# A change to a kernel

A Trainium2 kernel in raw Bass. Each change is traced through the code before it is run; then its result is given, and at the end why.

## The inputs

From the reference program:

~~~python
kernel_name = 'mk_recurrent_d1_jaxref_r4_9e49bf'
~~~

The reference program's inputs, by name, type and shape:

~~~text
L0_attn_hidden_states: float32 [4, 512, 512]
L0_attn_slope_rate: float32 [16, 1, 1]
L0_attn_w_qkv: float32 [6144, 512]
L0_attn_w_gate: float32 [2048, 512]
L0_attn_w_out: float32 [512, 2048]
L0_attn_norm_w: float32 [2048]
L0_ffn_router_weight: float32 [64, 512]
L0_ffn_router_bias: float32 [64]
L0_ffn_expert_bias: float32 [64, 512]
~~~

## The kernel

This version passes the check below. Parts that the changes do not touch are left out, as marked.

~~~python
from contextlib import ExitStack
import concourse.bass as bass
from concourse import mybir
F32 = mybir.dt.float32
F32R = mybir.dt.float32r
ALU = mybir.AluOpType
ACT = mybir.ActivationFunctionType
AX = mybir.AxisListType
NB = 4
T = 512
H = 512
NH = 16
HD = 128
NE = 64
C = 128
NPAIR = NH // 2
CYC = 2 * NPAIR
SLOTS = 28
DQW = 2 * C
LN_EPS = 1e-5
RMS_EPS = 1e-6
WARM = 8
EARLY = 4
NXT = 4
X11, X21, X22, XT3, XT1, XT2, XT4 = range(7)
A11, A12, AS1, AS2, AS3, AS4, A22 = range(7)
PROD = {1: (A11, X11), 2: (A12, X21), 3: (AS4, X22), 4: (A22, XT4), 5: (AS1, XT1), 6: (AS2, XT2), 7: (AS3, XT3)}
GV, GQ0, GG, GQ1 = range(4)
def build(nc, x, wp, small, rw, eb, out):
    with ExitStack() as ctx:
        def sb(name, shape, dt=F32):
            return ctx.enter_context(nc.sbuf_tensor(name, shape, dt))
        def pb(name):
            return ctx.enter_context(nc.psum_tensor(name, [128, 512], F32))
        def sem(name):
            return ctx.enter_context(nc.semaphore(name))
        dxh = nc.dram_tensor("dxh", (128, 14, T), F32, kind="Internal").ap()
        dxl = nc.dram_tensor("dxl", (128, 14, T), F32, kind="Internal").ap()
        dgd = nc.dram_tensor("dgd", (NB, T, H), F32, kind="Internal").ap()
        XH = sb("XH", [128, 14, T], F32R)
        XL = sb("XL", [128, 14, T], F32R)
        WH = sb("WH", [128, 2, 7 * 256], F32R)
        WL = sb("WL", [128, 2, 7 * 256], F32R)
        STG = sb("STG", [128, 3, 1024])
        ST = sb("ST", [128, 1024])
        OH = sb("OH", [128, 1024], F32R)
        OL = sb("OL", [128, 1024], F32R)
        Y = sb("Y", [128, 2, 4, H])
        Q = sb("Q", [128, 2, T])
        K = sb("K", [128, 2, T])
        G = sb("G", [128, 2, 2, T])
        VT = sb("VT", [128, 2, 2, T])
        V = sb("V", [128, 2, 4, C])
        P = sb("P", [128, 2, T])
        KD = sb("KD", [128, 3 * C])
        KV = sb("KV", [128, 3, C])
        SQ = sb("SQ", [128, T])
        GH = sb("GH", [128, 2, 2, T], F32R)
        GL = sb("GL", [128, 2, 2, T], F32R)
        SS = sb("SS", [128, 2, T])
        DQ = sb("DQ", [128, NH, DQW])
        XR = sb("XR", [128, NXT, H])
        RX = sb("RX", [128, 4, 2, NE], F32R)
        EH = sb("EH", [128, H], F32R)
        EL = sb("EL", [128, H], F32R)
        LG = sb("LG", [128, T])
        WT = sb("WT", [128, 2, T], F32R)
        M8 = sb("M8", [128, 4, 8])
        SC = sb("SC", [128, 4, NE])
        mx = sb("mx", [128, 4])
# ... lines 71 to 74 left out
        ones = sb("ones", [128, 4])
        half_ = sb("half_", [128, 4])
        ik = sb("ik", [128, 1])
        SMALL = sb("SMALL", [128, 2 * NH + 1])
        SL, NW, RB = SMALL[:, 0:NH], SMALL[:, NH:2 * NH], SMALL[:, 2 * NH:2 * NH + 1]
        KE = sb("KE", [128, NH])
# ... lines 81 to 86 left out
        rr = sb("rr", [128, 2, 4])
        BA = pb("BA")
        BS = [pb("BS0"), pb("BS1")]
        BD = pb("BD")
        PS = pb("PS")
        PT = pb("PT")
        PO = pb("PO")
        PX = pb("PX")
# ... lines 95 to 98 left out
        def dsem(name):
            s = sem(name)
            count[s.name] = 0
            return s
# ... lines 103 to 116 left out
        def raw(e, f):
            prog[e].append(f)
        def op(e, f):
            s = done[e]
            count[s.name] += 1
            prog[e].append(lambda eng: f(eng).then_inc(s, 1))
            return s, count[s.name]
        def dma(s, f):
            count[s.name] += 16
            prog["sp"].append(lambda eng: f(eng).then_inc(s, 16))
            return s, count[s.name]
        def wait(e, *tokens):
            for t in tokens:
                if t and t[1] > waited[e].get(t[0].name, 0):
                    waited[e][t[0].name] = t[1]
                    prog[e].append(lambda eng, t=t: eng.wait_ge(t[0], t[1]))
        def f32(ap):
            return ap.bitcast(F32)
        def mm3(eng, o, ah, al, bh, bl_, first, last, skip=False):
            eng.matmul(o, ah, bh, start=first, stop=False, skip_group_check=skip)
            eng.matmul(o, ah, bl_, start=False, stop=False, skip_group_check=skip)
            return eng.matmul(o, al, bh, start=False, stop=last, skip_group_check=skip)
        def chunk(k):
            return slice(k * C, (k + 1) * C)
# ... lines 141 to 143 left out
        tk = {}
        def constants():
# ... lines 146 to 150 left out
            def pe(e):
                for _ in range(WARM):
                    i = e.matmul(PX[:, 0:128], zero[:, 0:128], zero[:, 0:128], start=True, stop=True)
                return i
# ... lines 155 to 175 left out
            tk["half"] = tk["ix"]
        def decays(lo, hi):
            wait("act", tk["sl"], tk["ix"])
            for h in range(lo, hi):
                a = op("act", lambda e, h=h: e.activation(DQ[:, h, :], ixq, ACT.Exp, scale=SL[:, h:h + 1]))
                tk["decay", h] = a
        def decays_masked(lo, hi):
            hs = slice(lo, hi)
            wait("pool", tk["decay", hi - 1])
            a = op("pool", lambda e: e.affine_select(
                out=DQ[:, hs, 0:C], in_=DQ[:, hs, 0:C], compare_op=ALU.is_ge, fill=0.0, base=0,
                pattern=[[0, hi - lo], [1, C]], channel_multiplier=-1))
            for h in range(lo, hi):
                tk["dq", h] = a
        def end_decays():
            tk["ke"] = op("act", lambda e: e.activation(KE[:, :], SL, ACT.Exp, scale=ik[:, 0:1]))
            wait("act", tk["sv"])
            op("act", lambda e: e.activation(sv[:, :], sv[:, :], ACT.Silu))
        def keep_warm(*tokens):
            wait("pe", *tokens)
            def pe(e):
                for _ in range(WARM):
                    i = e.matmul(BD[:, 0:128], zero[:, 0:128], zero[:, 0:128], start=True, stop=True)
                return i
            op("pe", pe)
        def clear(i, token):
            wait("pe", token)
            tk["bs_free", i] = op("pe", lambda e: e.matmul(BS[i][:, :], zero[:, 0:128], zero, start=True, stop=True))
        def small_load():
            tk["sl"] = tk["nw"] = tk["rb"] = dma(s_sm, lambda e: e.dma_start(SMALL[:, :], small))
        RW = LG[:, 0:4 * NE].rearrange("p (a e) -> p a e", a=4)
        EB = SQ
        def router_loads():
            tk["rw"] = dma(s_rw, lambda e: e.dma_start(RW, rw))
            for k in range(2):
                tk["eb"] = dma(s_eb, lambda e, k=k: e.dma_start(EB[k * NE:(k + 1) * NE, :], eb))
        def router_parts():
            wait("dve", tk["rw"], tk["eb"])
            op("dve", lambda e: e.tensor_copy(RX[:, :, 0, :], RW))
            a = op("dve", lambda e: e.tensor_copy(EH[:, :], EB[:, :]))
            wait("dve", a)
            op("dve", lambda e: e.tensor_tensor(RX[:, :, 1, :], RW, f32(RX[:, :, 0, :]), ALU.subtract))
            tk["router"] = op("dve", lambda e: e.tensor_tensor(EL[:, :], EB[:, :], f32(EH[:, :]), ALU.subtract))
        xr_free = [None] * NXT
        xr_next = [0]
        def x_tile(b, t, *more):
            k = xr_next[0] % NXT
            xr_next[0] += 1
            wait("sp", xr_free[k], *more)
            return XR[:, k, :], dma(s_x[k], lambda e: e.dma_start(XR[:, k, :], x[b, t * 128:(t + 1) * 128, :])), k
        def x_stats(h, t, tiles):
# ... lines 227 to 236 left out
            tk["rs"] = tk["rs", h, t] = op("pool", lambda e: e.tensor_tensor(
                rs[:, h, t, :], ve[:, 0, :], half_[:, 0:2], ALU.pow))
        def normed(h, t, i, dst, src):
            return op("dve", lambda e: e.tensor_scalar(dst, src, mv[:, h, t, i, 0:1], rs[:, h, t, i:i + 1],
                                                       ALU.subtract, ALU.mult))
        def x_norm(h, t, tiles):
            (a0, tok0, _), (a1, tok1, _) = tiles
            wait("dve", tk["rs", h, t], tok0)
            a = op("dve", lambda e: e.scalar_tensor_tensor(nb[:, t:t + 1], mv[:, h, t, 1, 0:1], -1.0,
                                                           rs[:, h, t, 1:2], ALU.mult, ALU.mult))
            n0 = normed(h, t, 0, a0, a0)
            wait("act", a, tok1, tk["rs", h, t])
            n1 = op("act", lambda e: e.activation(a1, a1, ACT.Identity, bias=nb[:, t:t + 1],
                                                  scale=rs[:, h, t, 1:2]))
            tk["xn", h, t] = (n0, n1)
        def first_stats(b, ts, tiles):
            u = ts[0] // 2
            made = []
            for i, t in enumerate(ts):
                wait("dve", tiles[t][1])
                made.append(op("dve", lambda e, i=i, t=t: e.bn_stats(st6[:, 2 * u + i, :], tiles[t][0])))
            for i, t in enumerate(ts):
                wait("dve", made[i])
                a = op("dve", lambda e, i=i, t=t: e.bn_aggr(mv[:, 0, t, b, :], st6[:, 2 * u + i, :]))
            wait("dve", a, tk.get(("ve_read", u)))
            s = slice(ts[0], ts[1] + 1)
            a = op("dve", lambda e: e.tensor_scalar(ve[:, u, :], mv[:, 0, s, b, 1], LN_EPS, None, ALU.add))
            wait("pool", a, tk["half"])
            tk["rs"] = tk["ve_read", u] = a = op("pool", lambda e: e.tensor_tensor(
                rs[:, 0, s, b], ve[:, u, :], half_[:, 0:2], ALU.pow))
            for t in ts:
                tk["rs", 0, t, b] = a
        def first_norm0(t, tile):
            wait("dve", tk["rs", 0, t, 0])
            return normed(0, t, 0, tile[0], tile[0])
        def first_norm1(ts, tiles):
            s = slice(ts[0], ts[1] + 1)
            wait("dve", tk["rs", 0, ts[0], 1])
            a = op("dve", lambda e: e.scalar_tensor_tensor(nb[:, s], mv[:, 0, s, 1, 0], -1.0, rs[:, 0, s, 1],
                                                           ALU.mult, ALU.mult))
            wait("act", a, tk["rs", 0, ts[0], 1])
            for t in ts:
                ap, tok, k = tiles[t]
                wait("act", tok)
                tk["n1", t] = op("act", lambda e, t=t, ap=ap: e.activation(
                    ap, ap, ACT.Identity, bias=nb[:, t:t + 1], scale=rs[:, 0, t, 1:2]))
        def first_turn(tile, bank, *tokens):
            wait("pe", tk["ident"], *tokens)
            def pe(e):
                for kt in range(4):
                    m = e.transpose(bank[:, kt * 128:(kt + 1) * 128], tile[0][:, kt * 128:(kt + 1) * 128], ident[:, :])
                return m
            d = op("pe", pe)
            if tile[2] is not None:
                xr_free[tile[2]] = d
            return d
        def first_a(t, bank, d):
            s = slice(t * 128, (t + 1) * 128)
            a = bank[:, :].rearrange("p (k n) -> p k n", k=4)
            wait("act", d)
            ha = op("act", lambda e: e.activation(XH[:, 0:4, s], a, ACT.Copy))
            tk["ca", t] = op("act", lambda e: e.activation(
                Y[:, 0, t, :].rearrange("p (k n) -> p k n", k=4), a, ACT.Copy))
            wait("dve", tk["ca", t])
            tk["xa", 0, t] = op("dve", lambda e: e.tensor_tensor(XL[:, 0:4, s], a, f32(XH[:, 0:4, s]), ALU.subtract))
        def first_blocks(t, t0, t1, bank, more, *tokens):
            wait("pe", tk["n1", t], tk["neg"], *tokens)
            a, b = t0[t][0], t1[t][0]
            def pe(e):
                for k in range(2):
                    e.transpose(bank[:, chunk(k)], b[:, chunk(2 + k)], ident[:, :])
                for o, pos, sub in ((bank[:, 256:512], b[:, 256:512], b), (more[:, 0:256], b, a)):
                    for k in range(2):
                        e.matmul(o[:, chunk(k)], pos[:, chunk(k)], ident[:, :], start=True, stop=False)
                        m = e.matmul(o[:, chunk(k)], sub[:, chunk(k)], neg, start=False, stop=True)
                return m
            tk["d1", t] = d = op("pe", pe)
            xr_free[t1[t][2]] = d
        mixes = tuple(a.rearrange("p (k n) -> p k n", k=4) for a in (
            K[:, 0, :], K[:, 1, :], V[:, 0, :, :].rearrange("p k n -> p (k n)"),
            V[:, 1, :, :].rearrange("p k n -> p (k n)")))
        def first_views(t, bank, more):
            return (slice(t * 128, (t + 1) * 128), bank[:, :].rearrange("p (k n) -> p k n", k=4),
                    more[:, 0:256].rearrange("p (k n) -> p k n", k=2), mixes[t])
        def first_mix(t, bank, more):
            s, b, m, tt = first_views(t, bank, more)
            at_ = Y[:, 0, t, :].rearrange("p (k n) -> p k n", k=4)
            wait("dve", tk["d1", t], tk["ca", t])
            a = op("dve", lambda e: e.tensor_tensor(tt[:, 0:2, :], b[:, 2:4, :], at_[:, 0:2, :], ALU.add))
            wait("dve", a)
            wait("act", a)
            a = op("dve", lambda e: e.tensor_tensor(tt[:, 2:4, :], at_[:, 2:4, :], tt[:, 0:2, :], ALU.subtract))
            tk["hb", t] = op("act", lambda e: e.activation(XH[:, 4:8, s], b, ACT.Copy))
            tk["hm", t] = op("act", lambda e: e.activation(XH[:, 8:10, s], m, ACT.Copy))
            wait("act", a)
            tk["ht", t] = op("act", lambda e: e.activation(XH[:, 10:14, s], tt, ACT.Copy))
        def first_low(t, bank, more):
            s, b, m, tt = first_views(t, bank, more)
            wait("dve", tk["hm", t])
            tk["xb0", t] = op("dve", lambda e: e.tensor_tensor(XL[:, 4:8, s], b, f32(XH[:, 4:8, s]), ALU.subtract))
            tk["xm0", t] = op("dve", lambda e: e.tensor_tensor(XL[:, 8:10, s], m, f32(XH[:, 8:10, s]), ALU.subtract))
            en = "pool" if t < 3 else "dve"
            wait(en, tk["ht", t])
            tk["xt", 0, t] = op(en, lambda e: e.tensor_tensor(XL[:, 10:14, s], tt, f32(XH[:, 10:14, s]), ALU.subtract))
        def first_tokens(xb):
            for t in range(4):
                if xb < 2:
                    yield tk["xa", 0, t]
                elif xb in (X22, XT3):
                    yield tk["xb0", t]
                elif xb == XT1:
                    yield tk["xm0", t]
                else:
                    yield tk["xt", 0, t]
        def kind(g):
            c, k = divmod(g, 4)
            return (GV, GQ0, GQ1, GG)[k] if c == CYC - 1 else k
        stg_free = [None, None, None]
        def w_load(n):
            c, k = divmod(n, 5)
            wait("sp", *(stg_free[n % 3] or ()))
            tk["stg", n] = dma(s_stg[n % 3], lambda e: e.dma_start(
                STG[:, n % 3, :], wp[c % NPAIR, kind(4 * c + k) if k < 4 else k]))
        def w_sums(g):
            c, k = divmod(g, 4)
            n = 5 * c + k
            src = STG[:, n % 3, :]
            a11, a12, a21, a22 = (src[:, i * 256:(i + 1) * 256] for i in range(4))
            s1, s2, s3, s4 = (ST[:, i * 256:(i + 1) * 256] for i in range(4))
            wait("pool", tk["stg", n], tk.get("st_h"), tk.get("st_l"))
            a = op("pool", lambda e: e.tensor_tensor(s1, a21, a22, ALU.add))
            op("pool", lambda e: e.tensor_tensor(s3, a11, a21, ALU.subtract))
            wait("pool", a)
            a = op("pool", lambda e: e.tensor_tensor(s2, s1, a11, ALU.subtract))
            tk["s3", g] = a
            wait("pool", a)
            tk["s4", g] = op("pool", lambda e: e.tensor_tensor(s4, a12, s2, ALU.subtract))
        W_PARTS = [(0, 2, "stg", 0, 2), (2, 5, "s3", 0, 3), (5, 6, "s4", 3, 4), (6, 7, "stg", 3, 4)]
        def w_parts(g, which):
            c, k = divmod(g, 4)
            n = 5 * c + k
            u = g % 2
            for i in which:
                b0, b1, of, s0, s1 = W_PARTS[i]
                dst = slice(b0 * 256, b1 * 256)
                src = (STG[:, n % 3, :] if of == "stg" else ST)[:, s0 * 256:s1 * 256]
                old = [tk.get(("prod", g - 2, q)) for q, (wb, _) in PROD.items() if b0 <= wb < b1]
                wait("act", tk["stg", n] if of == "stg" else tk[of, g], *old)
                a = op("act", lambda e, dst=dst, src=src: e.activation(WH[:, u, dst], src, ACT.Copy))
                if of != "stg":
                    tk["st_h"] = a
                wait("pool", a)
                a = op("pool", lambda e, dst=dst, src=src: e.tensor_tensor(
                    WL[:, u, dst], src, f32(WH[:, u, dst]), ALU.subtract))
                if of != "stg":
                    tk["st_l"] = a
                for b in range(b0, b1):
                    tk["w", g, b] = a
                if i == 3:
                    stg_free[n % 3] = (a,)
                    if n + 3 < 5 * CYC:
                        w_load(n + 3)
        def o_parts(c):
            n = 5 * c + 4
            src = STG[:, n % 3, :]
            wait("act", tk["stg", n], tk.get(("y", c - 1, 0, 3)), tk.get(("y", c - 1, 1, 3)))
            a = op("act", lambda e: e.activation(OH[:, :], src, ACT.Copy))
            wait("pool", a)
            tk["o", c] = a = op("pool", lambda e: e.tensor_tensor(OL[:, :], src, f32(OH[:, :]), ALU.subtract))
            stg_free[n % 3] = (a,)
            if n + 3 < 5 * CYC:
                w_load(n + 3)
# ... lines 409 to 433 left out
            def pe(e):
                for kt in range(2):
                    w = slice(wb * 256 + kt * 128, wb * 256 + (kt + 1) * 128)
                    i = mm3(e, bank[:, :], WH[:, u, w], WL[:, u, w], XH[:, 2 * xb + kt, :], XL[:, 2 * xb + kt, :],
                            first and kt == 0, q in (2, 3, 4) and kt == 1, True)
                return i
# ... lines 440 to 464 left out
        def keep_u2(g, chain, d):
            dst = place(g, 0, 1)
            wait("act", d, *place_free(g, 0, 1))
            tk["u2", g] = op("act", lambda e: e.activation(dst, chain[:, :], ACT.Copy))
        def q_at(c, r, b):
            return STG[:, 2, b * T:(b + 1) * T] if c == CYC - 1 and r else Q[:, b, :]
        def k_at(c, r, b):
            return ST[:, b * T:(b + 1) * T] if c == CYC - 1 and r else K[:, b, :]
        def place(g, o, b):
            k = kind(g)
            if k == GV:
                return VT[:, o, b, :]
            if k == GG:
                return G[:, o, b, :]
            return (k_at if o else q_at)(g // 4, int(k == GQ1), b)
        def place_free(g, o, b):
            k = kind(g)
            if k == GV:
                return (tk.get(("vt_read", o, b)),)
            if k == GG:
                return (tk.get(("g_read", o, b), ()),)
            if k == GQ1 and g // 4 == CYC - 1:
                return (tk["st_h"], tk["st_l"]) if o else stg_free[2]
            return tk.get(("k_read" if o else "q_read", b), ())
# ... lines 489 to 504 left out
        def v_turn(c, r, b):
            wait("pe", tk["vt", c, r, b], tk["ident"], *tk.get("pt", ()))
            def pe(e):
                for t in range(4):
                    m = e.transpose(PT[:, chunk(t)], VT[:, r, b, chunk(t)], ident[:, :])
                return m
            d = op("pe", pe)
            tk["vt_read", r, b] = d
            wait("act", d, tk.get(("v_read", b)), *tk.pop(("v_first", b), ()))
            a = op("act", lambda e: e.activation(V[:, b, :, :], PT[:, :].rearrange("p (t n) -> p t n", t=4), ACT.Copy))
            tk["v", c, r, b] = a
            tk["pt"] = (a,)
# ... lines 517 to 520 left out
            def pe(e):
                for k in range(4):
                    m = e.matmul(PS[:, chunk(k)], kk[:, chunk(k)], q[:, chunk(k)], start=(k == 0), stop=True,
                                 skip_group_check=True)
                return m
# ... lines 526 to 533 left out
        def k_turn(c, r, b):
            h = 2 * (c % NPAIR) + r
            kk = k_at(c, r, b)
            wait("pe", tk["k", c, r, b], tk["ident"], *tk.get("pt", ()))
            def pe(e):
                for i in range(3):
                    m = e.transpose(PT[:, chunk(i)], kk[:, chunk(i)], ident[:, :])
                return m
# ... lines 542 to 549 left out
            def pe(e):
                for i in range(3):
                    m = e.matmul(PT[:, chunk(i)], KD[:, chunk(i)], V[:, b, i, :], start=True, stop=True)
                return m
# ... lines 554 to 563 left out
        def inter(c, r, b):
# ... lines 565 to 567 left out
            def pe(e):
                for k in (1, 2, 3):
                    m = e.matmul(PO[:, chunk(k)], KV[:, k - 1, :], q[:, chunk(k)], start=(k == 1), stop=False,
                                 skip_group_check=True)
                return m
            tk["inter"] = d = op("pe", pe)
            tk["q_read", b] = (d,)
            wait("dve", d)
            o = PO[:, C:4 * C].rearrange("p (k m) -> p k m", k=3)
            tk["scaled"] = op("dve", lambda e: e.tensor_tensor(
                o, o, DQ[:, h, C:2 * C].unsqueeze(1).to_broadcast([128, 3, C]), ALU.mult))
        def intra(c, r, b):
            wait("pe", tk["scaled"], tk["p", b], tk["v", c, r, b])
            def pe(e):
                for k in range(4):
                    m = e.matmul(PO[:, chunk(k)], V[:, b, k, :], P[:, b, chunk(k)], start=False, stop=True,
                                 skip_group_check=True)
                return m
            tk["out", c, r, b] = d = op("pe", pe)
            tk["p_read", b] = d
            tk["v_read", b] = d
        def save(c, r, b):
            wait("act", tk["out", c, r, b], tk["vt_read", r, b])
            tk["kept", r, b] = op("act", lambda e: e.activation(VT[:, r, b, :], PO[:, :], ACT.Copy))
            squares(c, r, b)
        def squares(c, r, b):
            late = c == CYC - 1 and r
            dst = LG if late and b else SQ
            wait("act", tk["out", c, r, b], tk["lg_read"] if late and b else tk.get("sq_read"))
            q = op("act", lambda e: e.activation(dst[:, :], PO[:, :], ACT.Square))
            tk["po"] = (q,)
            if late:
                tk["sq", b] = q
                return
            wait("pool", q)
            if c % NPAIR == 0 and r == 0:
                wait("pool", tk.get(("rms", b)))
                a = op("pool", lambda e: e.tensor_copy(SS[:, b, :], SQ[:, :]))
            else:
                wait("pool", tk["ss", b])
                a = op("pool", lambda e: e.tensor_tensor(SS[:, b, :], SS[:, b, :], SQ[:, :], ALU.add))
            tk["ss", b] = tk["sq_read"] = a
        def gate(c, r, b):
            late = c == CYC - 1 and not r
            gf = G[:, r, b, :]
            o = VT[:, r, b, :] if late else PO[:, :]
            h = 2 * (c % NPAIR) + r
            wait("dve", tk["kept", r, b] if late else tk["out", c, r, b], tk["g", c, r, b], tk["nw"])
            tk["gf", r, b] = op("dve", lambda e: e.scalar_tensor_tensor(gf, o, NW[:, h:h + 1], gf,
                                                                        ALU.mult, ALU.mult))
        def gate_high(c, r, b):
            wait("act", tk["gf", r, b])
            if c + 1 < CYC or r:
                squares(c, r, b)
            wait("act", tk.get(("y", c - 1, b, 3)))
            tk["gh", r, b] = op("act", lambda e: e.activation(GH[:, r, b, :], G[:, r, b, :], ACT.Copy))
        def gate_low(c, r, b):
            wait("dve", tk["gh", r, b])
            tk["gl", r, b] = tk["g_read", r, b] = op("dve", lambda e: e.tensor_tensor(
                GL[:, r, b, :], G[:, r, b, :], f32(GH[:, r, b, :]), ALU.subtract))
        def ypart(c, b, t, bank=None):
            bank, free = bank or (PX, tk.get("px", ()))
            wait("pe", tk["gl", 0, b], tk["gl", 1, b], tk["o", c], *free)
            def pe(e):
                s = slice(t * 128, (t + 1) * 128)
                for r in range(2):
                    o = slice(r * 512, (r + 1) * 512)
                    i = mm3(e, bank[:, :], GH[:, r, b, s], GL[:, r, b, s], OH[:, o], OL[:, o], r == 0, r == 1)
                return i
# ... lines 637 to 646 left out
            if bank is PX:
                tk["px"] = (a,)
        def seed(b, t, bank, *free):
            wait("act", tk["ya", b, t], *free)
            tk["seeded", b, t] = op("act", lambda e: e.activation(bank[:, :], Y[:, b, t, :], ACT.Copy))
        def seed_after(b, t, bank, key):
            seed(b, t, bank, tk[key])
        def ypart_half(c, r, b, t, bank):
            wait("pe", tk["gl", r, b], tk["o", c], tk["seeded", b, t])
            s, o = slice(t * 128, (t + 1) * 128), slice(r * 512, (r + 1) * 512)
            tk["yl", b, t] = op("pe", lambda e: mm3(e, bank[:, :], GH[:, r, b, s], GL[:, r, b, s], OH[:, o], OL[:, o],
                                                    False, r == 1, True))
        L = LG[:, 0:4 * NE].rearrange("p (t e) -> p t e", t=4)
        def dve_chain(f):
            a = op("dve", f)
            wait("dve", a)
            return a
        def ffn_logits(h, b):
            wait("pe", tk["router"], *tk.get("px", ()))
            if h:
                wait("pe", *[tk["xb", i] for i in range(7)])
            else:
                wait("pe", *first_tokens(X11), *first_tokens(X22), *first_tokens(XT1))
            terms = [(0, 0), (1, 1), (2, 2), (3, 3)] if b == 0 else [(0, 0), (0, 8), (1, 1), (1, 9), (2, 4), (3, 5)]
            def pe(e):
                for n, (kt, i) in enumerate(terms):
                    w = RX[:, kt, :, :].rearrange("p k e -> p (k e)")
                    e.matmul(PX[:, :], w, XH[:, i, :], start=(n == 0), stop=False)
                    m = e.matmul(PX[:, :], w, XL[:, i, :], start=False, stop=(n == len(terms) - 1))
                return m
            d = op("pe", pe)
            wait("act", d, tk["rb"], tk.get("lg_read"), tk["router"])
            tk["lg"] = op("act", lambda e: e.activation(LG[:, :], PX[:, :], ACT.Identity, bias=RB[:, 0:1]))
            tk["px"] = (tk["lg"],)
        def ffn_exp(b):
            wait("pe", tk["lg"], *tk.get("px", ()))
            def pe(e):
                for t in range(4):
                    m = e.transpose(PX[:, t * 128:(t + 1) * 128], LG[:, t * 128:(t + 1) * 128], ident[:, :])
                return m
            d = op("pe", pe)
            src = PX[:, :].rearrange("p (t k e) -> p t k e", t=4, k=2)
            wait("dve", d)
            dve_chain(lambda e: e.tensor_copy(SC[:, :, :], src[:, :, 0, :]))
            tk["px"] = (dve_chain(lambda e: e.tensor_tensor(SC[:, :, :], SC[:, :, :], src[:, :, 1, :], ALU.add)),)
            dve_chain(lambda e: e.tensor_reduce(mx[:, :], SC[:, :, :], AX.X, ALU.max))
            a = op("dve", lambda e: e.tensor_tensor(L, SC[:, :, :], mx[:, :].unsqueeze(2).to_broadcast([128, 4, NE]),
                                                    ALU.subtract))
            wait("act", a)
            tk["le"] = op("act", lambda e: e.activation(L, L, ACT.Exp))
        def ffn_scores(b):
            wait("dve", tk["le"])
            dve_chain(lambda e: e.tensor_reduce(zs[:, :], L, AX.X, ALU.add))
            dve_chain(lambda e: e.reciprocal(rz[:, :], zs[:, :]))
            dve_chain(lambda e: e.tensor_tensor(SC[:, :, :], L, rz[:, :].unsqueeze(2).to_broadcast([128, 4, NE]),
                                                ALU.mult))
            for t in range(4):
                a = op("dve", lambda e, t=t: e.max(M8[:, t, :], SC[:, t, :]))
            wait("dve", a)
            for t in range(4):
                a = op("dve", lambda e, t=t: e.match_replace(L[:, t, :], M8[:, t, :], SC[:, t, :], 0.0))
            tk["l"] = a
        def ffn_weights(b):
            wait("dve", tk["l"], tk.get(("sw_read", b)))
            op("dve", lambda e: e.tensor_reduce(sw[:, b, :], M8[:, :, :], AX.X, ALU.add))
            dve_chain(lambda e: e.tensor_tensor(SC[:, :, :], SC[:, :, :], L, ALU.subtract))
            wx = LG[:, :].rearrange("p (t k e) -> p t k e", t=4, k=2)
            dve_chain(lambda e: e.tensor_copy(wx[:, :, 0, :].bitcast(F32R), SC[:, :, :]))
            tk["wx"] = op("dve", lambda e: e.tensor_tensor(wx[:, :, 1, :], SC[:, :, :], wx[:, :, 0, :], ALU.subtract))
        def ffn_turn(b):
            wait("pe", tk["wx"], *tk.get("px", ()))
            def pe(e):
                for t in range(4):
                    s = slice(t * 128, (t + 1) * 128)
                    m = e.transpose(PX[:, s], LG[:, s], ident[:, :])
                return m
            d = op("pe", pe)
            tk["lg_read"] = d
            wait("act", d, tk.get(("wt_read", b)))
            tk["wt", b] = op("act", lambda e: e.activation(WT[:, b, :], PX[:, :], ACT.Copy))
            tk["px"] = (tk["wt", b],)
        def rms(b):
            tk["px"] = (rms_in(b, PX, 0, tk.get("px", ())),)
        def rms_in(b, bank, at_, free, more=None):
            wait("pe", tk["ss", b], *free)
            if more is not None:
                wait("pe", tk["sq", b])
            parts = [SS[:, b, :]] + ([] if more is None else [more[:, :]])
            def pe(e):
                for t in range(4):
                    for i, a in enumerate(parts):
                        m = e.matmul(bank[:, at_ + t * 4:at_ + (t + 1) * 4], a[:, t * 128:(t + 1) * 128], ones[:, :],
                                     start=(i == 0), stop=(i + 1 == len(parts)))
                return m
            d = op("pe", pe)
            tk["rms", b] = d
            src = bank[:, at_:at_ + 16].rearrange("p (t n) -> p t n", t=4)[:, :, 0]
            wait("dve", d, tk.get("rr_made"))
            a = op("dve", lambda e: e.tensor_scalar(sv[:, :], src, 1.0 / (NH * HD), RMS_EPS, ALU.mult, ALU.add))
            wait("pool", a, *[tk.get(("y_read", b, t)) for t in range(4)])
            tk["rr", b] = tk["rr_made"] = op("pool", lambda e: e.tensor_tensor(rr[:, b, :], sv[:, :], half_[:, :], ALU.pow))
            return a
        g_tiles = {}
        def g_tile_load(h, b, t):
            tile = x_tile(2 * h + b, t)
            g_tiles[h, b, t] = tile, xr_next[0] % NXT
            xr_next[0] += 1
        def g_make(h, b, t):
            (ap, tok, k), kg = g_tiles.pop((h, b, t))
            dst = XR[:, kg, :]
            wait("dve", tok, xr_free[kg])
            n = normed(h, t, b, dst, ap)
# ... lines 759 to 761 left out
            def pe(e):
                e.matmul(PX[:, :], w, EH[:, :], start=True, stop=False)
                return e.matmul(PX[:, :], w, EL[:, :], start=False, stop=True)
# ... lines 765 to 773 left out
            xr_free[kg] = tk["gd", h, b, t] = dma(s_gs[kg], lambda e: e.dma_start(
                dgd[2 * h + b, t * 128:(t + 1) * 128, :], dst))
        def g_load(h, b, t, ap, s, *free):
            wait("sp", tk["gd", h, b, t], *free)
            return dma(s, lambda e: e.dma_start(ap, dgd[2 * h + b, t * 128:(t + 1) * 128, :]))
        def final(h, b, t, xt, gt, s):
            (xa, xtok), (ga, gtok) = xt, gt
            wait("dve", gtok, tk["rr", b], tk["ya", b, t])
            a = op("dve", lambda e: e.scalar_tensor_tensor(ga, Y[:, b, t, :], rr[:, b, t:t + 1], ga,
                                                           ALU.mult, ALU.mult))
            tk["y_read", b, t] = a
            wait("pool", a, xtok)
            a = op("pool", lambda e: e.tensor_tensor(xa, xa, ga, ALU.add))
            wait("sp", a)
            return a, dma(s, lambda e: e.dma_start(out[2 * h + b, t * 128:(t + 1) * 128, :], xa))
        def final_last(b, t, bank, xt, gt, s, en):
            (xa, xtok), (ga, gtok) = xt, gt
            wait("dve", gtok, tk["rr", b], tk["yl", b, t])
            tk["y_read", b, t] = a = op("dve", lambda e: e.scalar_tensor_tensor(
                ga, bank[:, :], rr[:, b, t:t + 1], ga, ALU.mult, ALU.mult))
            wait(en, a, xtok)
            a = op(en, lambda e: e.tensor_tensor(xa, xa, ga, ALU.add))
            wait("sp", a)
            return dma(s, lambda e: e.dma_start(out[2 + b, t * 128:(t + 1) * 128, :], xa))
        U = XR[:, 2:4, :].rearrange("p a n -> p (a n)")[:, 0:7 * C].rearrange("p (k n) -> p k n", k=7)
        UH = WT[:, :, :].rearrange("p a n -> p (a n)")[:, 0:7 * C].rearrange("p (k n) -> p k n", k=7)
        def x_second(t):
            assert xr_next[0] % NXT == 0
            load_tiles(1, t)
            xr_next[0] += 2
        def x_second_stats(t):
            x_stats(1, t, tile_of[1, t])
        def x_second_norm(t):
            x_norm(1, t, tile_of[1, t])
        def unit_turn(t, kk):
            tiles = tile_of[1, t]
            wait("pe", tk["ident"], *tk["xn", 1, t], *tk.get("px", ()))
            def pe(e):
                for i, (b, kt) in enumerate(((0, kk), (0, kk + 2), (1, kk + 2), (1, kk))):
                    m = e.transpose(PX[:, chunk(i)], tiles[b][0][:, chunk(kt)], ident[:, :])
                return m
# ... lines 815 to 822 left out
        def unit_sub(o, x_, y_):
            return op("dve", lambda e: e.tensor_tensor(U[:, o, :], x_, y_, ALU.subtract))
        def unit_mix(t, kk):
            wait("dve", tk["ua"])
            a = unit_sub(XT1, U[:, XT3, :], U[:, X11, :])
            wait("dve", a)
            tk["um"] = unit_sub(XT2, U[:, X22, :], U[:, XT1, :])
        def unit_more(t, kk):
            wait("dve", tk["um"])
            unit_sub(XT3, U[:, XT2, :], U[:, X11, :])
            tk["um"] = unit_sub(XT4, U[:, X21, :], U[:, XT2, :])
        def unit_high(t, kk):
            wait("act", tk["um"], tk.get("uh_free"), tk["wt_read", 0], tk["wt_read", 1])
            tk["uh"] = op("act", lambda e: e.activation(UH, U, ACT.Copy))
        def unit_low(t, kk):
            wait("dve", tk["uh"])
            a = op("dve", lambda e: e.tensor_tensor(U.bitcast(F32R), U, f32(UH), ALU.subtract))
            s = slice(t * 128, (t + 1) * 128)
            wait("sp", tk["uh"], a)
            dma(s_us, lambda e: e.dma_start(dxh[:, kk::2, s], f32(UH)))
            d = dma(s_us, lambda e: e.dma_start(dxl[:, kk::2, s], U))
            xr_free[2] = xr_free[3] = tk["uh_free"] = tk["us"] = d
        def x_block(i, free):
            s = slice(2 * i, 2 * i + 2)
            wait("sp", tk["us"], free)
            dma(s_xb[i], lambda e: e.dma_start(f32(XH[:, s, :]), dxh[:, s, :]))
            tk["xb", i] = dma(s_xb[i], lambda e: e.dma_start(f32(XL[:, s, :]), dxl[:, s, :]))
        at = {}
        def plan(s, f, *a):
            at.setdefault(s, []).append((f, a))
        def inserts(s):
            for f, a in at.pop(s, ()):
                f(*a)
        later = []
        def flush():
            while later:
                f, a = later.pop(0)
                f(*a)
        def heads_of(c, base):
            steps = (k_turn, scores, states, inter, intra, gate, gate_high, gate_low)
            for r, s in ((0, base + 7), (1, base + 21)):
                for b, o in ((0, (7, 7, 9, 11, 13, 13, 14, 15)), (1, (11, 10, 13, 15, 17, 17, 18, 19))):
                    for f, k in zip(steps, o):
                        plan(s + k, f, c, r, b)
            for s, r, b in ((9, 0, 0), (11, 0, 1), (21, 1, 0), (25, 1, 1)):
                plan(base + s, v_turn, c, r, b)
            for b, ss in (((0, (38, 40, 42, 44)), (1, (46, 48, 50, 52))) if c + 2 < CYC else
                          ((0, (38, 39, 40, 41)), (1, (42, 43, 44, 45)))):
                for t, s in enumerate(ss):
                    plan(base + s, ypart, c, b, t)
# ... lines 873 to 892 left out
        tails = {}
        def tail_load(i, free, xa, ga):
            b, t = divmod(i, 4)
            f = free()
            wait("sp", *f)
            xt = dma(s_tx[i], lambda e: e.dma_start(xa, x[2 + b, t * 128:(t + 1) * 128, :]))
            tails[i] = (xa, xt), (ga, g_load(1, b, t, ga, s_tg[i]))
        tile_of = {}
        def load_tiles(h, t):
            tile_of[h, t] = [x_tile(2 * h + i, t) for i in range(2)]
        for c in range(CYC):
            b0 = SLOTS * c
            plan(b0 + (27 if c + 1 < CYC else 18), o_parts, c)
            for k in range(4):
                g = 4 * c + k
                if g + 2 < 4 * CYC:
                    s = SLOTS * c + 7 * k + (k == 0)
                    plan(s + 2, w_sums, g + 2)
                    plan(s + 3, w_parts, g + 2, (0,))
                    plan(s + 4, w_parts, g + 2, (1,))
                    plan(s + 7 - (k == 0), w_parts, g + 2, (2, 3))
        for c in range(CYC):
            (heads_of if c + 1 < CYC else last_heads)(c, SLOTS * c)
        for h in range(2):
            for b in range(2):
                base = SLOTS * ((NPAIR + 1) * h + b)
                for s, f, *a in ((27, ffn_logits, h, b), (29, ffn_exp, b), (31, ffn_scores, b), (33, ffn_weights, b),
                                 (35, ffn_turn, b)):
                    plan(base + s, f, *a)
                if h == 0:
                    lo, hi = (EARLY, 10) if b == 0 else (10, NH)
                    plan(base + 29, decays, lo, hi)
                    plan(base + 31, decays_masked, lo, hi)
                base += 2 * SLOTS
                for t, s in enumerate((27, 29, 32, 35)):
                    plan(base + s - 5, g_tile_load, h, b, t)
                    plan(base + s, g_make, h, b, t)
        plan(2, router_loads)
        plan(12, router_parts)
        for t, (load, stats, norm, s0, s1) in enumerate(((121, 124, 126, 131, 145), (147, 150, 153, 159, 173),
                                                         (174, 176, 178, 181, 189), (190, 192, 194, 201, 207))):
            plan(load, x_second, t)
            plan(stats, x_second_stats, t)
            plan(norm, x_second_norm, t)
            for kk, s in enumerate((s0, s1)):
                for i, f in enumerate((unit_turn, unit_mix, unit_more, unit_high, unit_low)):
                    plan(s + i, f, t, kk)
        fin = {}
        def final_load(b, t):
            xt = x_tile(b, t)
            k = xr_next[0] % NXT
            xr_next[0] += 1
            fin[b, t] = (*xt, XR[:, k, :], g_load(0, b, t, XR[:, k, :], s_gl[k], xr_free[k]), k)
        def final_first(b, t):
            xa, xtok, k, ga, gtok, kg = fin[b, t]
            xr_free[kg], xr_free[k] = final(0, b, t, (xa, xtok), (ga, gtok), s_out[k])
        base = SLOTS * NPAIR
        plan(base + 11, rms, 0)
        plan(base + 15, rms, 1)
        for i, (b, t) in enumerate((b, t) for b in range(2) for t in range(4)):
            plan(base + 13 + 3 * i, final_load, b, t)
            plan(base + 17 + 3 * i, final_first, b, t)
        t0 = [(G[:, t // 2, t % 2, :], dma(s_xs[t], lambda e, t=t: e.dma_start(
            G[:, t // 2, t % 2, :], x[0, t * 128:(t + 1) * 128, :])), None) for t in range(4)]
        small_load()
        t1 = [x_tile(1, t) for t in range(4)]
        for n in range(3):
            w_load(n)
        constants()
        first_stats(0, (0, 1), t0)
        first_stats(0, (2, 3), t0)
        d0 = []
        banks0 = (PS, PT, PO, PX)
        for t in range(4):
            n = first_norm0(t, t0[t])
            d0.append(first_turn(t0[t], banks0[t], n, tk["warm"]))
        decays(0, EARLY)
        end_decays()
        decays_masked(0, EARLY)
        keep_warm()
        first_stats(1, (0, 1), t1)
        first_a(0, PS, d0[0])
        first_a(1, PT, d0[1])
        w_parts(0, (0,))
        first_norm1((0, 1), t1)
        first_stats(1, (2, 3), t1)
        first_a(2, PO, d0[2])
        first_a(3, PX, d0[3])
        w_sums(0)
        first_norm1((2, 3), t1)
        pairs = ((BD, BS[1]), (PS, BS[0]), (PT, PX), (PO, BS[1]))
        free = ((), (tk["xa", 0, 0],), (tk["xa", 0, 1], tk["xa", 0, 3]), (tk["xa", 0, 2],))
        for t in range(3):
            first_blocks(t, t0, t1, *pairs[t], *free[t])
        first_mix(0, *pairs[0])
        w_parts(0, (1,))
        first_mix(1, *pairs[1])
        first_low(0, *pairs[0])
        first_blocks(3, t0, t1, *pairs[3], *free[3], tk["xm0", 0])
        first_mix(2, *pairs[2])
        first_low(1, *pairs[1])
        clear(0, tk["xm0", 1])
        product(0, 1)
        first_mix(3, *pairs[3])
        first_low(2, *pairs[2])
        first_low(3, *pairs[3])
        product(0, 2)
        clear(1, tk["xm0", 3])
        w_parts(0, (2, 3))
        w_parts(1, (0,))
        w_sums(1)
        w_parts(1, (1, 2, 3))
        tk["bd_free"], tk["ps"], tk["pt"], tk["po"], tk["px"] = (
            (tk["xb0", 0],), (tk["xb0", 1],), (tk["xb0", 2],), (tk["xb0", 3],), (tk["xm0", 2],))
        for b in range(2):
            tk["k_read", b] = (tk["xt", 0, b],)
            tk["v_first", b] = (tk["xt", 0, 2 + b],)
            for o in range(2):
                tk["g_read", o, b] = tk["d1", 3]
        for g in range(4 * CYC):
            c, k = divmod(g, 4)
            s = SLOTS * c + 7 * k
            h = c // NPAIR
            last = g + 1 == 4 * CYC
            for i, (n, q) in enumerate(((g, 6), (g, 5), (g, 2), (g, 7), (g + 1, 1), (g, 4), (g, 3))):
                if (n == g or not last) and ("prod", n, q) not in tk:
                    product(n, q)
                if i == 4:
                    flush()
                inserts(s + i)
                if i == (1 if kind(g) in (GQ0, GQ1) else 0):
                    flush()
        base = SLOTS * (CYC - 1)
        c = CYC - 1
        tail_load(5, lambda: stg_free[1], STG[:, 1, 0:T], STG[:, 1, T:2 * T])
        tail_load(6, lambda: (*tk["k_read", 0], *tk["k_read", 1]), ST[:, 0:T], ST[:, T:2 * T])
        tail_load(7, lambda: (*tk["q_read", 0], tk["p_read", 0]), STG[:, 2, 0:T], P[:, 0, :])
        banks = (PX, BS[0], BA, PS, BS[1], BD, PO, PX)
        ends = []
        def halves(r, b, ts):
            for t in ts:
                ypart_half(c, r, b, t, banks[4 * b + t])
        def finals(i, en):
            ends.append(final_last(*divmod(i, 4), banks[i], *tails[i], s_to[i], en))
        seed(1, 0, BS[1], tk["bs_free", 1])
        inter(c, 1, 1)
        flush()
        seed(1, 1, BD, *tk["bd_free"])
        gate_low(c, 1, 0)
        rms_in(0, PT, 0, tk["pt"], SQ)
        halves(0, 0, (0, 1))
        intra(c, 1, 1)
        halves(0, 0, (2, 3))
        gate(c, 0, 1)
        gate_high(c, 0, 1)
        gate(c, 1, 1)
        gate_low(c, 0, 1)
        gate_high(c, 1, 1)
        gate_low(c, 1, 1)
        seed(1, 2, PO, *tk["po"])
        halves(1, 0, range(4))
        rms_in(1, PT, 16, (tk["rr", 0],), LG)
        finals(0, "pool")
        seed(1, 3, PX, tk["y_read", 0, 0])
        finals(1, "dve")
        halves(0, 1, range(4))
        finals(2, "pool")
        finals(3, "dve")
        halves(1, 1, range(4))
        finals(4, "pool")
        finals(5, "dve")
        finals(6, "pool")
        finals(7, "dve")
        assert not at, at.keys()
        wait("sp", *ends)
        for i in range(NXT):
            if count[s_out[i].name]:
                wait("sp", (s_out[i], count[s_out[i].name]))
        with nc.Block() as block:
            @block.tensor
            def _(eng):
                for f in prog["pe"]:
                    f(eng)
            @block.scalar
            def _(eng):
                for f in prog["act"]:
                    f(eng)
            @block.vector
            def _(eng):
                for f in prog["dve"]:
                    f(eng)
            @block.gpsimd
            def _(eng):
                for f in prog["pool"]:
                    f(eng)
            @block.sync
            def _(eng):
                for f in prog["sp"]:
                    f(eng)
def layout(a):
    import numpy as np
    def tiles(w):
        return w.T.reshape(4, 128, w.shape[0]).transpose(1, 0, 2).reshape(128, -1)
# ... lines 1096 to 1106 left out
    return {
        "x": np.asarray(a["L0_attn_hidden_states"]),
        "wp": wp,
        "small": np.concatenate([np.tile(np.asarray(a["L0_attn_slope_rate"]).reshape(1, NH), (128, 1)),
# ... lines 1111 to 1115 left out
def kernel(**inputs):
# ... lines 1117 to 1121 left out
    for name, a in layout(inputs).items():
        arrays[f"in_{name}"] = a = np.ascontiguousarray(a)
        args.append(nc.dram_tensor(f"in_{name}", a.shape, mybir.dt.from_np(a.dtype), kind="ExternalInput").ap())
    out = nc.dram_tensor("out_0", (NB, T, H), F32, kind="ExternalOutput").ap()
# ... lines 1126 to 1129 left out
~~~

## The check

Each version is built for the chip and then run in the instruction-level simulator with its race detector on. The run must end, and the outputs must be finite and agree with the reference within bounds. A version can fail by a data race, a semaphore race, a deadlock, NaN or inf, wrong values, a read of memory that it has not written, or a refusal by the build. The simulator fills memory that was never written with NaN and refuses most reads of bytes that still belong to an earlier tile. The race detector takes semaphore waits and drains, with what follows from them, as order. Queue order serves between TensorE's matmuls and transposes, except in the row-tile case below; on another engine it does not order a compute instruction's write after an earlier compute instruction's read, whatever the distance. It also counts as data races, when nothing orders them, two engines on one PSUM bank and 32-partition quadrant, reads included; two matmuls from different row tiles of one tiling mode into one bank and quadrant; and two Pool instructions in which different Q7 cores both read or both write the same 16 partitions, the cores being counted from each operand's start partition. A wait on an engine's compute instruction covers its earlier compute instructions. Most reads of SBUF or PSUM bytes last written under another tensor's name are refused, padding included.

## Change 1, to the kernel above

~~~diff
--- before.py
+++ after.py
@@ -591,14 +591,9 @@
             tk["kept", r, b] = op("act", lambda e: e.activation(VT[:, r, b, :], PO[:, :], ACT.Copy))
             squares(c, r, b)
         def squares(c, r, b):
-            late = c == CYC - 1 and r
-            dst = LG if late and b else SQ
-            wait("act", tk["out", c, r, b], tk["lg_read"] if late and b else tk.get("sq_read"))
-            q = op("act", lambda e: e.activation(dst[:, :], PO[:, :], ACT.Square))
+            wait("act", tk["out", c, r, b], tk.get("sq_read"))
+            q = op("act", lambda e: e.activation(SQ[:, :], PO[:, :], ACT.Square))
             tk["po"] = (q,)
-            if late:
-                tk["sq", b] = q
-                return
             wait("pool", q)
             if c % NPAIR == 0 and r == 0:
                 wait("pool", tk.get(("rms", b)))
@@ -678,7 +673,7 @@
             wait("act", d, tk["rb"], tk.get("lg_read"), tk["router"])
             tk["lg"] = op("act", lambda e: e.activation(LG[:, :], PX[:, :], ACT.Identity, bias=RB[:, 0:1]))
             tk["px"] = (tk["lg"],)
-        def ffn_exp(b):
+        def ffn_max(b):
             wait("pe", tk["lg"], *tk.get("px", ()))
             def pe(e):
                 for t in range(4):
@@ -690,9 +685,10 @@
             dve_chain(lambda e: e.tensor_copy(SC[:, :, :], src[:, :, 0, :]))
             tk["px"] = (dve_chain(lambda e: e.tensor_tensor(SC[:, :, :], SC[:, :, :], src[:, :, 1, :], ALU.add)),)
             dve_chain(lambda e: e.tensor_reduce(mx[:, :], SC[:, :, :], AX.X, ALU.max))
-            a = op("dve", lambda e: e.tensor_tensor(L, SC[:, :, :], mx[:, :].unsqueeze(2).to_broadcast([128, 4, NE]),
-                                                    ALU.subtract))
-            wait("act", a)
+            tk["lx"] = op("dve", lambda e: e.tensor_tensor(
+                L, SC[:, :, :], mx[:, :].unsqueeze(2).to_broadcast([128, 4, NE]), ALU.subtract))
+        def ffn_exp(b):
+            wait("act", tk["lx"])
             tk["le"] = op("act", lambda e: e.activation(L, L, ACT.Exp))
         def ffn_scores(b):
             wait("dve", tk["le"])
@@ -727,16 +723,12 @@
             tk["px"] = (tk["wt", b],)
         def rms(b):
             tk["px"] = (rms_in(b, PX, 0, tk.get("px", ())),)
-        def rms_in(b, bank, at_, free, more=None):
+        def rms_in(b, bank, at_, free):
             wait("pe", tk["ss", b], *free)
-            if more is not None:
-                wait("pe", tk["sq", b])
-            parts = [SS[:, b, :]] + ([] if more is None else [more[:, :]])
             def pe(e):
                 for t in range(4):
-                    for i, a in enumerate(parts):
-                        m = e.matmul(bank[:, at_ + t * 4:at_ + (t + 1) * 4], a[:, t * 128:(t + 1) * 128], ones[:, :],
-                                     start=(i == 0), stop=(i + 1 == len(parts)))
+                    m = e.matmul(bank[:, at_ + t * 4:at_ + (t + 1) * 4], SS[:, b, t * 128:(t + 1) * 128], ones[:, :],
+                                 start=True, stop=True)
                 return m
             d = op("pe", pe)
             tk["rms", b] = d
@@ -916,26 +908,27 @@
         for h in range(2):
             for b in range(2):
                 base = SLOTS * ((NPAIR + 1) * h + b)
-                for s, f, *a in ((27, ffn_logits, h, b), (29, ffn_exp, b), (31, ffn_scores, b), (33, ffn_weights, b),
-                                 (35, ffn_turn, b)):
+                for s, f, *a in ((27, ffn_logits, h, b), (29, ffn_max, b), (33, ffn_exp, b), (36, ffn_scores, b),
+                                 (39, ffn_weights, b), (45, ffn_turn, b)):
                     plan(base + s, f, *a)
                 if h == 0:
                     lo, hi = (EARLY, 10) if b == 0 else (10, NH)
-                    plan(base + 29, decays, lo, hi)
-                    plan(base + 31, decays_masked, lo, hi)
+                    plan(base + 33, decays, lo, hi)
+                    plan(base + 36, decays_masked, lo, hi)
                 base += 2 * SLOTS
                 for t, s in enumerate((27, 29, 32, 35)):
                     plan(base + s - 5, g_tile_load, h, b, t)
                     plan(base + s, g_make, h, b, t)
         plan(2, router_loads)
         plan(12, router_parts)
-        for t, (load, stats, norm, s0, s1) in enumerate(((121, 124, 126, 131, 145), (147, 150, 153, 159, 173),
-                                                         (174, 176, 178, 181, 189), (190, 192, 194, 201, 207))):
+        for t, (load, stats, norm, s0, s1) in enumerate(((119, 122, 125, 129, 143), (144, 147, 149, 153, 161),
+                                                         (162, 168, 169, 171, 179), (180, 182, 184, 187, 199))):
             plan(load, x_second, t)
             plan(stats, x_second_stats, t)
             plan(norm, x_second_norm, t)
             for kk, s in enumerate((s0, s1)):
-                for i, f in enumerate((unit_turn, unit_mix, unit_more, unit_high, unit_low)):
+                at.setdefault(s, []).insert(0, (unit_turn, (t, kk)))
+                for i, f in ((1, unit_mix), (2, unit_more), (4, unit_high), (5, unit_low)):
                     plan(s + i, f, t, kk)
         fin = {}
         def final_load(b, t):
@@ -971,21 +964,20 @@
         decays_masked(0, EARLY)
         keep_warm()
         first_stats(1, (0, 1), t1)
+        w_sums(0)
         first_a(0, PS, d0[0])
         first_a(1, PT, d0[1])
-        w_parts(0, (0,))
         first_norm1((0, 1), t1)
         first_stats(1, (2, 3), t1)
+        w_parts(0, (0, 1))
+        first_norm1((2, 3), t1)
         first_a(2, PO, d0[2])
         first_a(3, PX, d0[3])
-        w_sums(0)
-        first_norm1((2, 3), t1)
         pairs = ((BD, BS[1]), (PS, BS[0]), (PT, PX), (PO, BS[1]))
         free = ((), (tk["xa", 0, 0],), (tk["xa", 0, 1], tk["xa", 0, 3]), (tk["xa", 0, 2],))
         for t in range(3):
             first_blocks(t, t0, t1, *pairs[t], *free[t])
         first_mix(0, *pairs[0])
-        w_parts(0, (1,))
         first_mix(1, *pairs[1])
         first_low(0, *pairs[0])
         first_blocks(3, t0, t1, *pairs[3], *free[3], tk["xm0", 0])
@@ -1001,7 +993,8 @@
         w_parts(0, (2, 3))
         w_parts(1, (0,))
         w_sums(1)
-        w_parts(1, (1, 2, 3))
+        plan(2, w_parts, 1, (1,))
+        plan(3, w_parts, 1, (2, 3))
         tk["bd_free"], tk["ps"], tk["pt"], tk["po"], tk["px"] = (
             (tk["xb0", 0],), (tk["xb0", 1],), (tk["xb0", 2],), (tk["xb0", 3],), (tk["xm0", 2],))
         for b in range(2):
@@ -1039,9 +1032,9 @@
         flush()
         seed(1, 1, BD, *tk["bd_free"])
         gate_low(c, 1, 0)
-        rms_in(0, PT, 0, tk["pt"], SQ)
         halves(0, 0, (0, 1))
         intra(c, 1, 1)
+        rms_in(0, PT, 0, tk["pt"])
         halves(0, 0, (2, 3))
         gate(c, 0, 1)
         gate_high(c, 0, 1)
@@ -1051,13 +1044,14 @@
         gate_low(c, 1, 1)
         seed(1, 2, PO, *tk["po"])
         halves(1, 0, range(4))
-        rms_in(1, PT, 16, (tk["rr", 0],), LG)
         finals(0, "pool")
         seed(1, 3, PX, tk["y_read", 0, 0])
         finals(1, "dve")
-        halves(0, 1, range(4))
         finals(2, "pool")
         finals(3, "dve")
+        halves(0, 1, (0,))
+        rms_in(1, PT, 16, (tk["rr", 0],))
+        halves(0, 1, (1, 2, 3))
         halves(1, 1, range(4))
         finals(4, "pool")
         finals(5, "dve")
~~~

### Trace

**Step 1. Hunks in order.**
- `squares`: the late branch is gone. All squares go through SQ and are added into SS. LG as a destination and `tk["sq", b]` are dropped.
- `ffn_exp` is split into `ffn_max` (PX, SC, mx, L) and `ffn_exp` (L on ACT), joined by `tk["lx"]`.
- `rms_in`: the `more` operand is dropped, leaving one matmul per t from SS.
- FFN slots move to 27/29/33/36/39/45, and the decays to 33 and 36.
- `x_second` slots move. `unit_turn` goes to the front of its slot, and high/low move to +4/+5 (XR, U, UH, PX).
- Prologue: `w_sums(0)` and `w_parts(0, (0, 1))` come earlier, and `first_a(2)`, `first_a(3)` later (ST, WH, WL, PO, PX).
- `w_parts(1, (1, 2, 3))` becomes `plan(2, w_parts, 1, (1,))` and `plan(3, w_parts, 1, (2, 3))`.
- Tail: both `rms_in` calls move, and `halves(0, 1, ...)` is split (PT, rr, BS1).

**Step 2. Squares in the tail.** Does the last `squares(c, 1, 1)` overwrite SQ too early? ACT waits for `tk.get("sq_read")`, which is the Pool add that last read SQ. Pool waits for `q` and for `tk["ss", b]`. `rms_in` then waits for `tk["ss", b]`. For b=1 the add is emitted in `gate_high(c, 1, 1)`, ahead of `rms_in(1, ...)`. Dropping `tk["lg_read"]` is harmless because LG is no longer written there. PO is reused by `seed(1, 2, PO, *tk["po"])`. Its token is the square, and ACT had waited for `tk["gf", 1, 1]` before that square, so the DVE read of PO is covered as well.

**Step 3. FFN split.** `ffn_max` has DVE wait for the transposes `d` before writing L, so PE has finished reading LG. `ffn_exp` waits for `tk["lx"]`. For h=0, b=0 the turn is at 45 and the next logits are at 28+27=55, which wait for `lg_read`. b=1 ends at 73, and `g_make` first runs at 83. For h=1 the turns are at 297 and 325, and the first make is at 252+56+27=335. Heads 4 to 9 are masked at slot 36, while cycle 2 scores at 56+7+7=70. Heads 10 to 15 are masked at 64 and first needed in cycle 5, after 140. The order holds.

**Step 4. Second-half x tiles.** `g_make(0, 1, 3)` sits at 84+35=119, the same slot as `x_second(0)`. It was planned earlier, so it is emitted first and its `xr_free` is visible. At that point xr_next is 4+16=20, so the assert holds. The turns are at 129/143, 153/161, 171/179 and 187/199, and the loads at 144, 162 and 180 each follow the preceding kk=1 turn. Each `unit_low` at s+5 comes before the next turn, at least 8 slots later. The last one is at 204, before product (32, 1) at slot 221. `unit_turn` is partly left out, so its own waits are not judged.

**Step 5. Prologue.** Can ACT and Pool block each other? Pool order is the pow for tiles 0 and 1, `w_sums(0)`, the pow for tiles 2 and 3, then the WL parts. ACT order is `first_a(0)`, `first_a(1)`, n1 for 0 and 1, the WH parts (waiting for `s3`), n1 for 2 and 3, then `first_a(2)`, `first_a(3)`. The pow that n1 needs stands before the WL ops that wait on ACT, so there is no cycle. `first_blocks` still waits for the `xa` tokens of PS, PT, PX and PO.

**Step 6. Planned parts of g=1.** The planning loop has run before the prologue. For c=0, k=0: `s = SLOTS * c + 7 * k + (k == 0)` gives s=1. It therefore makes `plan(s + 2, w_sums, g + 2)`, which is `plan(3, w_sums, 2)`, then parts of g=2 at slots 4, 5 and 7. The new `plan(3, w_parts, 1, (2, 3))` runs afterwards. Since `plan` does `setdefault(s, []).append`, slot 3 holds `w_sums(2)` first and `w_parts(1, (2, 3))` after it. Nothing at slot 3 uses the insert at the front.

**Step 7. What that order does to ST.** Slot 2 emits `w_parts(1, (1,))`. ACT and Pool read ST[0:768] and set `st_h`, `st_l`. At slot 3 `w_sums(2)` waits for `tk["stg", 2]`, `st_h` and `st_l`, all of which only cover part 1 of g=1. It then writes s1, s3, s2, and finally s4 = ST[:, 768:1024]. Next, part 2 of g=1 takes `(5, 6, "s4", 3, 4)`. ACT waits for `tk["s4", 1]`, an older Pool count, and copies ST[:, 768:1024] to WH[:, 1, 1280:1536].

Is the ACT read ordered against Pool's s4 write of g=2? ACT's wait names only the g=1 increment. `old` has no product of g=-1. Pool's s4 write waits for its own s2 and for `st_h` of part 1, not for this later copy. Neither side waits for the other, so this is an unordered read and write of the same SBUF bytes.

**Step 8. Consequence beyond the race.** Pool's subtraction for WL follows the g=2 s4 write in its queue, so it reads the g=2 s4. Even if the ACT copy happened to catch the g=1 data, WH+WL would give g=2's s4 for unit g=1. The values would be wrong too, but the missing order exists on every schedule and is met in slot 3.

**Step 9. Tail.** `rms_in(0, PT, 0, tk["pt"])` waits for `ss` of b=0, and nothing between the old and new places touches PT. `rms_in(1)` waits for `tk["rr", 0]`, which follows the DVE read of PT. `finals(4)` comes after `tk["rr", 1]` is made. The Pool add of squares stands ahead of `finals(0, "pool")`, so PE is not left waiting in a cycle.

**Step 10. Weighing.** Every other hunk is closed by its waits. The slot 3 collision leaves ACT's read of s4 for g=1 unordered with Pool's overwrite for g=2. Wrong weights would follow, but the detector should report the race first. The forecast is a data race on ST[:, 768:1024].

Verdict before the run: it fails with a data race (chance of passing: 4 in 100).

### Result

The version failed with a data race.

~~~text
RaceCondition: Single-core race (core 0)
WRITE(ST) without proper synchronization with prior op READ(ST) which is Activation instruction #42, but this WRITE is only synchronized with Activation instructions through #40.
Prior Instruction I-6069 : ACT Activation wait:S[s_pool]>=31 out=[dt.float32r@WH_set+3072:[[3584, 128], [1, 256]]] in=[dt.float32@ST_set+768:[[1024, 128], [1, 256]], 0, 1, 0] func=ActivationFunctionType.Copy  update:S[s_act]++1
Current Instruction I-10064 :  PL TensorTensor wait:S[s_pool]>=35 out=[dt.float32@ST_set+768:[[1024, 128], [1, 256]]] in=[dt.float32@STG_set+2304:[[3072, 128], [1, 256]], dt.float32@ST_set+256:[[1024, 128], [1, 256]]] op=AluOpType.subtract  update:S[s_pool]++1
~~~

## Trying a fix

Step 7 found this fault. The READ, Activation #42 on `ST_set+768`, is part 2 of g=1; the WRITE, the Pool subtract waiting for `s_pool` 35, is g=2's s4, covered only through Activation #40. In slot 3, `w_parts(1, (2, 3))` must be emitted before `w_sums(2)`.

~~~diff
--- before.py
+++ after.py
@@ -995,5 +995,5 @@
         w_sums(1)
         plan(2, w_parts, 1, (1,))
-        plan(3, w_parts, 1, (2, 3))
+        at.setdefault(3, []).insert(0, (w_parts, (1, (2, 3))))
         tk["bd_free"], tk["ps"], tk["pt"], tk["po"], tk["px"] = (
             (tk["xb0", 0],), (tk["xb0", 1],), (tk["xb0", 2],), (tk["xb0", 3],), (tk["xm0", 2],))
~~~

At the front of slot 3, part 2 updates `st_h` and `st_l` before `w_sums(2)` waits for them, so both the ACT copy and the Pool subtraction read g=1's s4 before it is replaced. The parts still precede the first g=1 product that needs them, at slot 7, and `w_load(4)` still precedes slot 27. No new wait cycle arises. The remaining risk is a second fault in the moved FFN, x or tail work, some of it resting on left-out lines. Chance of passing: 88 in 100.

The patched version passed the check.

The pass confirms the reordering of slot 3; it was not run on a chip. The patch cures the fault and keeps both parts in slot 3; g=2's sums are now emitted after them, as they were before the change. "at slot 7" is wrong for the moved parts: they serve products 3 and 4, and the first is (1, 4) at slot 12. The warning about left-out lines guessed at no content.

## Why change 1 failed

The rule, from the message: a write needs a wait that covers another engine's earlier read. A token protects only those calls that are emitted after it is renewed. Before the change, `w_parts(1, (1, 2, 3))` ran before any slot, so `w_sums(2)` took the renewed `st_h` and `st_l`. A chip would be harmed: by the code, WH+WL yields g=2's s4 for g=1 (not run).

The trace in hindsight. The forecast of the failing version was right. Steps 6 and 7 decided it: `w_sums(2)` first in slot 3, then an s4 copy whose wait names only g=1's sum.

One phrase in step 7 is false: "all of which only cover part 1 of g=1". `tk["stg", 2]` is the DMA token of g=2's load; only `st_h` and `st_l` name part 1. The finding stands. Step 1 is also wrong that `w_parts(0, (0, 1))` as a whole comes earlier: part 1 does, but part 0 now stands later, after `first_norm1((0, 1), t1)` and `first_stats(1, (2, 3), t1)`. Step 5 traces the new order correctly.

Step 8's wrong values follow from the code, but no run showed them; the patched version lacks that fault. Step 4 left the waits of `unit_turn` unjudged because its lines are partly left out. The patched version's pass shows no fault in the other hunks together, in the simulator only; none of them was tested alone.

To carry over. When a call that reads a shared scratch buffer is moved into a slot list, check which writers of the buffer's next contents are now emitted ahead of it, in the same slot or an earlier one, and whether the tokens they wait on are renewed before or after they are emitted.
